# A change to a kernel

A Trainium2 kernel in raw Bass. Each change is traced through the code before it is run; then its result is given, and at the end why.

## The inputs

From the reference program:

~~~python
kernel_name = 'mk_macaron_d4_jaxref_r8_8a83c4'
~~~

The reference program's inputs, by name, type and shape:

~~~text
L0_attn_x: float32 [8, 512, 128]
L0_attn_Wqkv: float32 [384, 128]
L0_attn_bqkv: float32 [384]
L0_attn_Wr: float32 [257, 8]
L0_attn_br: float32 [257]
L0_ffn_gate_w: float32 [8, 128]
L0_ffn_experts_gate_up: float32 [8, 352, 128]
L0_ffn_experts_down: float32 [8, 128, 176]
L0_ffn_shared_gate_w: float32 [352, 128]
L0_ffn_shared_up_w: float32 [352, 128]
L0_ffn_shared_down_w: float32 [128, 352]
L0_ffn_shared_expert_gate_w: float32 [1, 128]
L1_attn_Wq: float32 [128, 128]
L1_attn_Wk: float32 [128, 128]
L1_attn_Wv: float32 [128, 1024]
L1_attn_Wo: float32 [1024, 128]
L1_ffn_in_proj_w: float32 [384, 128]
L1_ffn_in_proj_b: float32 [384]
L1_ffn_out_w: float32 [128, 128]
L1_ffn_out_b: float32 [128]
L1_ffn_ln1_g: float32 [128]
L1_ffn_ln1_b: float32 [128]
L1_ffn_router_w: float32 [8, 128]
L1_ffn_router_b: float32 [8]
L1_ffn_w1: float32 [8, 128, 128]
L1_ffn_b1: float32 [8, 128]
L1_ffn_w2: float32 [8, 128, 128]
L1_ffn_b2: float32 [8, 128]
L1_ffn_ln2_g: float32 [128]
L1_ffn_ln2_b: float32 [128]
L2_attn_Wq: float32 [128, 128]
L2_attn_Wv: float32 [128, 128]
L2_attn_Wc: float32 [128, 128]
L2_attn_Wp1: float32 [128, 128]
L2_attn_Wp2: float32 [128, 128]
L2_attn_identity: float32 [128]
L2_ffn_router_w: float32 [8, 128]
L2_ffn_expert_fc: float32 [8, 128, 512]
L2_ffn_expert_proj: float32 [8, 128, 512]
L3_attn_Wq: float32 [16, 8, 128]
L3_attn_bq: float32 [16, 8]
L3_attn_Wk: float32 [16, 8, 128]
L3_attn_bk: float32 [16, 8]
L3_attn_Wv: float32 [16, 8, 128]
L3_attn_bv: float32 [16, 8]
L3_attn_Wo: float32 [128, 128]
L3_attn_bo: float32 [128]
L3_ffn_router_w: float32 [64, 128]
L3_ffn_w_gate: float32 [64, 128, 96]
L3_ffn_w_up: float32 [64, 128, 96]
L3_ffn_w_down: float32 [64, 96, 128]
L3_ffn_ws_gate_up: float32 [128, 192]
L3_ffn_ws_down: float32 [96, 128]
~~~

## The kernel

This version passes the check below. Parts that the changes do not touch are left out, as marked.

~~~python
import numpy as np
import concourse.bass as bass
from concourse import mybir
from contextlib import ExitStack
F32 = mybir.dt.float32
BF16 = mybir.dt.bfloat16
U32 = mybir.dt.uint32
I32 = mybir.dt.int32
ALU = mybir.AluOpType
ACT = mybir.ActivationFunctionType
AX = mybir.AxisListType
NB, T, D = 8, 512, 128
N = NB * T
TILES = T // 128
HEADS, HD = 16, 8
# ... lines 16 to 18 left out
        self.sem, self.base = sem, base
# ... lines 20 to 22 left out
    count = 0
# ... lines 24 to 30 left out
    def sb(self, name, shape, dt=F32):
        return self.ctx.enter_context(self.nc.sbuf_tensor(f"{self.name}_{name}", shape, dt))
    def ps(self, name, shape=(128, 512), dt=F32):
        return self.ctx.enter_context(self.nc.psum_tensor(f"{self.name}_{name}", list(shape), dt))
    def sem(self, name):
        s = self.ctx.enter_context(self.nc.semaphore(f"{self.name}_{name}"))
        self.sems.append(s)
        return s
# ... lines 39 to 61 left out
        src = v[bass.ds(b * TILES + k, 1)]
# ... lines 63 to 69 left out
        dst = v[bass.ds(b * TILES + k, 1)]
# ... lines 71 to 74 left out
def bc(ap, n):
    return ap.unsqueeze(2).to_broadcast([ap.shape[0], ap.shape[1], n])
def prep(nc, name, W, src, xnt, xn=None, permuted=False, affine=None, route=None, eps=1e-5):
    with Stage(nc, name) as st:
        xt = st.sb("xt", [128, 2, TILES, D])
# ... lines 80 to 86 left out
        ident = st.sb("ident", [128, 128])
# ... lines 88 to 91 left out
        kind = route and route["kind"]
        if route:
# ... lines 94 to 96 left out
            AT = NB * TILES
# ... lines 98 to 101 left out
            mx = st.sb("mx", [128, AT])
            ex = st.sb("ex", [128, AT, E])
            sm = st.sb("sm", [128, AT])
            ri = st.sb("ri", [128, AT])
# ... lines 106 to 116 left out
            parts = st.sb("parts", [128, AT, G * R])
            gT = st.sb("gT", [G * R, NB, T])
        const_in = st.sem("const_in")
        x_in = [st.sem(f"x_in{s}") for s in range(2)]
# ... lines 121 to 141 left out
            def _(sp):
                sp.dma_start(ident[:], W["ident"]).then_inc(const_in, 16)
                if affine:
                    for j in range(2):
                        sp.dma_start(gb[:, j, :], W[affine[j]].to_broadcast([128, D])).then_inc(const_in, 16)
                if route:
                    sp.dma_start(wr[:], W[route["w"]]).then_inc(const_in, 16)
                    sp.dma_start(rb[:], W[route["b"]].to_broadcast([128, R])).then_inc(const_in, 16)
                    sp.dma_start(iota[:], W["iota8"][:, 0:E].unsqueeze(1).to_broadcast([128, AT, E])).then_inc(const_in, 16)
                with sp.Fori(0, NB // 2) as i:
                    for s in range(2):
                        b = i * 2 + s
                        sp.wait_ge(x_free, b + 1)
                        load_tiles(sp, xt[:, s], src, b, permuted, x_in[s])
# ... lines 156 to 179 left out
                def link(ins, done=0):
                    STEPS[0] += 1
                    ins.then_inc(dve, 1)
                    v.wait_ge(dve, done + STEPS[0])
                    v.sem_inc(paced, 1)
# ... lines 185 to 319 left out
def moe(nc, name, W, kind, X, xnt, table, hn=None, permuted=False):
    F = {"L0": 1760, "L1": 1024, "L2": 4096}[kind]
    C = -(-F // 128)
    rows = [min(128, F - 128 * c) for c in range(C)]
    GR = 27 if kind == "L0" else 8
    NS = 8 if kind == "L2" else C
# ... lines 326 to 330 left out
        xT = st.sb("xT", [128, 2, T])
        xt = st.sb("xt", [128, 2, TILES, D])
        xo = st.sb("xo", [128, 2, TILES, D])
# ... lines 334 to 340 left out
        psO = [st.ps(f"psO{i}") for i in range(2)]
# ... lines 342 to 357 left out
        const_in = st.sem("const_in")
        sel_cast = st.sem("sel_cast")
        x_in = [st.sem(f"x_in{s}") for s in range(2)]
# ... lines 361 to 369 left out
        out_done = st.sem("out_done")
        stored = [st.pool_dma_sem(64 * (NB // 2)) for s in range(2)]
# ... lines 372 to 402 left out
            def _(pool):
                if kind == "L1":
                    pool.memset(half[:], -0.5).then_inc(half_set, 1)
                    pool.wait_ge(half_set, 1)
                pool.sem_inc(sum_free, 2)
                with pool.Fori(0, NB // 2) as i:
                    for s in range(2):
                        b = i * 2 + s
                        if kind == "L1":
                            pool.wait_ge(var_done, b + 1)
                            pool.tensor_tensor(rstd[:], vare[:], half[:], ALU.pow).then_inc(rstd_done, 1)
                        pool.wait_ge(out_done, b + 1)
                        store_tiles(pool, X, xo[:, s], b, permuted, stored[s].sem)
                for s in range(2):
                    stored[s].wait(pool, 64 * (NB // 2))
# ... lines 418 to 520 left out
                    def link(ins):
                        STEPS[0] += 1
                        ins.then_inc(dve, 1)
                        v.wait_ge(dve, i * PER + STEPS[0])
                        v.sem_inc(paced, 1)
# ... lines 526 to 587 left out
def attention(nc, name, W, kind, xnt, S, X, out):
    key = {"rel": "A0", "block": "A1", "causal": "A2", "plain": "A3"}[kind]
    DV = 64 if kind == "causal" else HD
    VW = HEADS * DV
# ... lines 592 to 595 left out
    U = TILES * 4 if block_kind else TILES * HEADS
    PERT = U // TILES
    OB = 2 if kind == "causal" else 1
    OT = VW // 128
# ... lines 600 to 603 left out
    split = kind in ("plain", "causal")
    BUF = 2 if ahead else 1
    between = [u for u in range(12, U) if (u - 12) % 16 < 9][:QK + NV] if ahead else []
    with Stage(nc, name) as st:
        ident = st.sb("ident", [128, 128])
        wq = st.sb("wq", [128, 4, 128])
        wk = st.sb("wk", [128, 4, 128])
        bq = st.sb("bq", [128, 4])
        bk = st.sb("bk", [128, 4])
        wv = st.sb("wv", [128, VW])
        xT = st.sb("xT", [128, 2, T])
        xt = st.sb("xt", [128, 2, TILES, D])
        q = st.sb("q", [128, BUF, 4, 4, T], BF16 if split else F32)
        if split:
            kA = st.sb("kA", [128, BUF, 4, T], BF16)
            kB = st.sb("kB", [128, BUF, 4, T], BF16)
            staged = st.sb("staged", [128, 8, T])
            whole = st.sb("whole", [128, 4, T], BF16)
# ... lines 622 to 624 left out
            rest = st.sb("rest", [128, 2, T])
            second = st.sb("second", [128, 2, T], BF16)
            keys_split = st.sem("keys_split")
            dve_step = st.sem("dve_step")
# ... lines 629 to 631 left out
            pool_step = st.sem("pool_step")
            bias_scaled = st.sem("bias_scaled")
# ... lines 634 to 637 left out
            va = st.sb("va", [128, BUF, TILES, VW])
        else:
            va = st.sb("va", [128, BUF, TILES, HEADS, 32])
            oU = st.sb("oU", [128, 2, T])
        p = st.sb("p", [128, 4, T])
        pT = st.sb("pT", [128, 3, T])
        nm = st.sb("nm", [128, 4, 4])
        rs = st.sb("rs", [128, TILES, HEADS])
        ri = st.sb("ri", [128, 2, HEADS])
        o = st.sb("o", [128, 2, VW])
        xo = st.sb("xo", [128, 2, TILES, D])
# ... lines 649 to 651 left out
        psO = [st.ps("psO", [128, 512 * OB])] if wide else [st.ps(f"psO{i}") for i in range(2)]
        if added:
            t = st.sb("t", [128, 4, T])
        if kind in ("causal", "block"):
            mask = st.sb("mask", [128, T])
        if block_kind:
            ident16 = st.sb("ident16", [128, 128], BF16)
# ... lines 659 to 666 left out
            bv = st.sb("bv", [128, VW])
        if projected:
            wo = st.sb("wo", [128, OT, D])
            oT = st.sb("oT", [128, 2, VW])
            if kind != "causal":
                bo = st.sb("bo", [128, D])
        const_in = st.sem("const_in")
        x_in = [st.sem(f"x_in{s}") for s in range(2)]
# ... lines 675 to 681 left out
        scores_ready = st.sem("scores_ready")
        added_done = st.sem("added_done")
        max_done = st.sem("max_done")
        probs_done = st.sem("probs_done")
        turned = st.sem("turned")
# ... lines 687 to 692 left out
        tile_scaled = st.sem("tile_scaled")
# ... lines 694 to 696 left out
        out_done = st.sem("out_done")
        stored = [st.pool_dma_sem(64 * (NB // 2)) for s in range(2)]
# ... lines 699 to 702 left out
        NCN = 6 + (kind in ("causal", "block")) + (kind == "rel") + (kind != "causal") + split + projected + (
            projected and kind != "causal")
# ... lines 705 to 709 left out
            def link(ins):
                STEPS[0] += 1
                ins.then_inc(step, 1)
                eng.wait_ge(step, STEPS[1] + STEPS[0])
                eng.sem_inc(paced, 1)
# ... lines 715 to 732 left out
        with nc.Block() as block:
            @block.sync
            def _(sp):
                def const(dst, src):
                    sp.dma_start(dst, src).then_inc(const_in, 16)
# ... lines 738 to 757 left out
                def load_x(b, s):
                    sp.wait_ge(in_free, b + 1)
                    sp.dma_start(xT[:, s], xnt[:, bass.ds(b * T, T)]).then_inc(x_in[s], 16)
# ... lines 761 to 984 left out
            def _(a):
# ... lines 986 to 989 left out
                def take(b, s, j):
# ... lines 991 to 993 left out
                    if split and j < QK:
# ... lines 995 to 1000 left out
                        a.activation(taken[:, j], psP[j % 2][:], ACT.Identity, bias=bias_n[:, j:j + 1],
                                     scale=slots[:, 0:1] if j < 4 else scale_n[:, 0:1]).then_inc(staged_done, 1)
# ... lines 1003 to 1010 left out
                def pair(i, last):
                    for s in range(2):
# ... lines 1013 to 1017 left out
                        for u in range(U):
# ... lines 1019 to 1022 left out
                            src = t[:, u % 4] if added else psS[u % 2][:]
# ... lines 1024 to 1028 left out
                            else:
                                L = width(it)
                                ins = a.activation(p[:, u % 4, 0:L], src[:, 0:L], ACT.Exp, bias=nm[:, u % 4, 0:1],
                                                   scale=-1.0, accum_out=rs[:, it, h:h + 1])
# ... lines 1033 to 1042 left out
            def _(v):
# ... lines 1044 to 1082 left out
                def pair(i, last):
                    STEPS = [0]
                    def link(ins):
                        STEPS[0] += 1
                        ins.then_inc(dve, 1)
                        v.wait_ge(dve, i * PER + STEPS[0])
                    for s in range(2):
# ... lines 1090 to 1125 left out
                        def scale_tile(it):
                            n = b * TILES + it
                            if wide:
                                v.wait_ge(tile_done, n + 1)
                                O = psO[0][:, 0:VW].rearrange("p (h d) -> p h d", h=HEADS)
                            else:
                                v.wait_ge(tile_turned, n + 1)
                                O = psP[1][:].rearrange("p (h d) -> p h d", h=HEADS)[:, :, 0:HD]
                            link(v.reciprocal(ri[:, it % 2], rs[:, it]))
                            dst = o[:, it % 2].rearrange("p (h d) -> p h d", h=HEADS)
                            v.tensor_tensor(dst, O, bc(ri[:, it % 2], DV), ALU.mult).then_inc(tile_scaled, 1)
                            if kind == "rel":
                                v.wait_ge(res_in[s], i * 64 + 64)
                                stored[s].wait(v, i * 64)
                                v.wait_ge(tile_scaled, n + 1 + 1)
                                v.tensor_tensor(xo[:, s, it], o[:, it % 2], xt[:, s, it], ALU.add).then_inc(out_done, 1)
# ... lines 1142 to 1148 left out
                        def finish_tile(it):
# ... lines 1150 to 1152 left out
                            stored[s].wait(v, i * 64)
                            if kind == "causal":
                                v.tensor_tensor(xo[:, s, it], psP[0][:, 0:D], xt[:, s, it], ALU.add).then_inc(out_done, 1)
                            else:
                                link(v.tensor_tensor(xo[:, s, it], psP[0][:, 0:D], bo[:], ALU.add))
                                v.tensor_tensor(xo[:, s, it], xo[:, s, it], xt[:, s, it], ALU.add).then_inc(out_done, 1)
# ... lines 1159 to 1173 left out
                        v.wait_ge(out_done, b * TILES + TILES + 1)
                        v.sem_inc(res_free, 1)
                    assert STEPS[0] == PER, (STEPS[0], PER)
                if ahead:
                    for j in range(QK + NV):
                        take(0, 0, j)
                if split:
                    STEPS = [0, 0]
                    for j in range(4, 8):
                        split_block(v, 1, dve_step, keys_split, 0, 0, j, STEPS)
# ... lines 1184 to 1189 stand in the diff
    with Stage(nc, name) as st:
        ident = st.sb("ident", [128, 128])
        ones = st.sb("ones", [128, 128])
        w0 = st.sb("w0", [128, 2, 2, 128])
        x = st.sb("x", [128, 2, 2, 128])
        a = st.sb("a", [128, 2, 128])
        b_ = st.sb("b", [128, 2, 128])
# ... lines 1197 to 1199 left out
        rows = st.sb("rows", [128, 2])
# ... lines 1201 to 1204 left out
        psX = [st.ps(f"psX{m}", [128, 2, 256]) for m in range(2)]
        const_in = st.sem("const_in")
# ... lines 1207 to 1218 left out
        stored = st.sem("stored")
        with nc.Block() as block:
            @block.sync
            def _(sp):
                sp.dma_start(ident[:], W["ident"]).then_inc(const_in, 16)
                for m in range(2):
                    for t in range(2):
                        sp.dma_start(w0[:, m, t], W["P_w"][2 * m + t]).then_inc(const_in, 16)
                sp.wait_ge(x_ready, 2 * (1 + GROW + SETTLE))
                for m in range(2):
                    sp.dma_start(PT[m], x[:, m, 1]).then_inc(stored, 16)
                sp.wait_ge(stored, 32)
            @block.gpsimd
            def _(pool):
                pool.memset(half[:], -0.5)
                pool.memset(ones[:], 1.0).then_inc(ones_set, 1)
                pool.wait_ge(ones_set, 1)
                pool.wait_ge(total_copied, 1)
                pool.tensor_tensor(inv[:], tot[:], half[:], ALU.pow).then_inc(inv_done, 1)
# ... lines 1238 to 1259 left out
            def _(s_):
                s_.wait_ge(total_ready, 1)
                s_.copy(tot[:], psA[0][:, 0, 0:2]).then_inc(total_copied, 1)
# ... lines 1263 to 1295 left out
def scan_attention(nc, name, W, xnt, X, PT):
    LEVELS = 9
    size = [513] + [256 >> k for k in range(LEVELS)]
    with Stage(nc, name) as st:
        wq = st.sb("wq", [128, 128])
        wv = st.sb("wv", [128, 128])
# ... lines 1302 to 1306 left out
        xT = st.sb("xT", [128, 2, T])
# ... lines 1308 to 1315 left out
        xt = st.sb("xt", [128, 2, TILES, D])
        xo = st.sb("xo", [128, 2, TILES, D])
# ... lines 1318 to 1322 left out
        def add(left, right, out, m, need):
# ... lines 1324 to 1342 left out
        const_in = st.sem("const_in")
        eps_set = st.sem("eps_set")
        x_in = [st.sem(f"x_in{s}") for s in range(2)]
# ... lines 1346 to 1361 left out
        out_done = st.sem("out_done")
        out_free = st.sem("out_free")
        stored = [st.pool_dma_sem(64 * (NB // 2)) for s in range(2)]
# ... lines 1365 to 1385 left out
            def _(pool):
                pool.memset(eps[:], 1e-8).then_inc(eps_set, 1)
                with pool.Fori(0, NB // 2) as i:
                    for s in range(2):
                        b = i * 2 + s
                        pool.wait_ge(out_done, b + 1)
                        store_tiles(pool, X, xo[:, s], b, False, stored[s].sem)
                for s in range(2):
                    stored[s].wait(pool, 64 * (NB // 2))
# ... lines 1395 to 1494 left out
EX, FX, CAP = 64, 96, 64
# ... lines 1496 to 1498 left out
        ident = st.sb("ident", [128, 128])
# ... lines 1500 to 1504 left out
        xT = st.sb("xT", [128, 2, T])
        xt = st.sb("xt", [128, 2, TILES, D])
        xo = st.sb("xo", [128, 2, TILES, D])
        lg = st.sb("lg", [128, TILES, EX])
        mx = st.sb("mx", [128, TILES])
        ex = st.sb("ex", [128, TILES, EX])
        sm = st.sb("sm", [128, TILES])
        ri = st.sb("ri", [128, TILES])
# ... lines 1513 to 1528 left out
        psO = st.ps("psO")
        const_in = st.sem("const_in")
        x_in = [st.sem(f"x_in{s}") for s in range(2)]
# ... lines 1532 to 1543 left out
        out_done = st.sem("out_done")
        stored = [st.pool_dma_sem(64 * (NB // 2)) for s in range(2)]
# ... lines 1546 to 1569 left out
            def _(pool):
                wide = XW[0:N, D:ROWX].rearrange("(g p) c -> g p c", p=128)
                with pool.Fori(0, NB // 2) as i:
                    for s in range(2):
                        b = i * 2 + s
                        pool.wait_ge(chosen, b + 1)
                        for k in range(TILES):
                            pool.dma_start(wide[bass.ds(b * TILES + k, 1)].rearrange("o p c -> (o p) c"),
                                           wt[:, s, k]).then_inc(w_stored[s].sem, 16)
                        pool.wait_ge(out_done, b + 1 + 1)
                        store_tiles(pool, X[0:N], xo[:, s], b, False, stored[s].sem)
                for s in range(2):
                    stored[s].wait(pool, 64 * (NB // 2))
                    w_stored[s].wait(pool, 64 * (NB // 2))
# ... lines 1584 to 1608 left out
            def _(a):
                with a.Fori(0, NB // 2) as i:
                    for s in range(2):
                        b = i * 2 + s
                        a.wait_ge(shifted, b + 1)
                        a.activation(ex[:], lg[:], ACT.Exp).then_inc(exps_done, 1)
                        a.wait_ge(shared_ready, b + 1)
                        a.activation(sg[:], psG[0:FX], ACT.Silu).then_inc(silu_done, 1)
# ... lines 1617 to 1625 left out
                    def link(ins):
                        STEPS[0] += 1
                        ins.then_inc(dve, 1)
                        v.wait_ge(dve, i * PER + STEPS[0])
                        v.sem_inc(paced, 1)
# ... lines 1631 to 1682 left out
def experts64(nc, name, W, XW, X, SLOT):
    with Stage(nc, name) as st:
        ident = st.sb("ident", [128, 128])
# ... lines 1686 to 1690 left out
        wv = st.sb("wv", [CAP, 2])
# ... lines 1692 to 1697 left out
        const_in = st.sem("const_in")
# ... lines 1699 to 1701 left out
        turned = st.sem("turned")
# ... lines 1703 to 1712 left out
        with nc.Block() as block:
            @block.sync
            def _(sp):
                sp.dma_start(ident[:], W["ident"]).then_inc(const_in, 16)
                with sp.Fori(0, EX // 4) as i:
                    for s in range(4):
                        e = i * 4 + s
                        sp.wait_ge(earlier_added, e + 1)
                        sp.dma_start(idx[:, s], SLOT[bass.ds(e, 1)].rearrange("o c -> c o")).then_inc(idx_in[s], 16)
                        sp.wait_ge(down_done, e + 1)
                        sp.dma_start(wgu[:, s], W["L3_wgu"][:, bass.ds(e, 1)].rearrange("p o a f -> p (o a) f")).then_inc(w_in[s], 16)
                        sp.dma_start(wd[:, s], W["L3_wd"][bass.ds(e, 1)].rearrange("o f d -> (o f) d")).then_inc(w_in[s], 16)
            @block.gpsimd
            def _(pool):
                def gather(k, n):
                    pool.wait_ge(idx_in[k], n * 16 + 16)
                    pool.wait_ge(turned, n * 4 + k + 3)
                    pool.wait_ge(picked, n * 4 + k + 1)
                    pool.sem_inc(paced, 1)
                    pool.indirect_dma_start(out=xg[:, k], out_offset=None, in_=XW,
                                            in_offset=bass.IndirectOffsetOnAxis(ap=idx[:, k], axis=0)
                                            ).then_inc(gathered[k % 2].sem, 16)
                def add(k, e):
# ... lines 1736 to 1769 left out
            def _(a):
                with a.Fori(0, EX // 4) as i:
                    for s in range(4):
                        e = i * 4 + s
                        a.wait_ge(up_done, e + 1)
                        a.activation(sg[:, s % 2], psH[s % 2][0:FX, 0:CAP], ACT.Silu).then_inc(silu_done, 1)
# ... lines 1776 to 1794 left out
RW = 511
# ... lines 1796 to 1799 left out
def relative(nc, name, W, xnt, PR):
    U = TILES * HEADS
    def offsets(it):
        return {0: (127, 384), TILES - 1: (0, 384)}.get(it, (0, RW + 1))
    with Stage(nc, name) as st:
        wq = st.sb("wq", [128, 4, 128])
        bq = st.sb("bq", [128, 4])
        wrel = st.sb("wrel", [128, 4, RW + 1])
        xT = st.sb("xT", [128, 2, T])
# ... lines 1809 to 1811 left out
        psR = [st.ps(f"psR{i}") for i in range(4)]
        const_in = st.sem("const_in")
        x_in = [st.sem(f"x_in{s}") for s in range(2)]
# ... lines 1815 to 1820 left out
        with nc.Block() as block:
            @block.sync
            def _(sp):
# ... lines 1824 to 1826 left out
                with sp.Fori(0, NB // 2) as i:
                    for s in range(2):
# ... lines 1829 to 1831 left out
                        for u in range(U):
                            sp.wait_ge(rel_copied, b * U + u + 1 + 1)
                            dst = PR[bass.ds(b * U + u, 1), 0:128 * RW].rearrange("o (p w) -> (o p) w", w=RW)
# ... lines 1835 to 1865 left out
            def _(v):
                v.wait_ge(const_in, 48)
                with v.Fori(0, NB // 2) as i:
                    for s in range(2):
                        b = i * 2 + s
                        for m in range(4):
                            v.wait_ge(proj_done, b * 4 + m + 1)
                            v.tensor_scalar(q[:, m], psP[m % 2][:], bq[:, m:m + 1], None, ALU.add).then_inc(q_copied, 1)
            @block.scalar
            def _(a):
# ... lines 1876 to 1878 left out
                with a.Fori(0, NB // 2) as i:
                    for s in range(2):
                        b = i * 2 + s
                        for u in range(U):
# ... lines 1883 to 1888 left out
                            a.activation(rp[:, u % 4, 0:n], psR[u % 4][:, 0:n], ACT.Copy, scale=-1.0).then_inc(rel_copied, 1)
# ... lines 1890 to 1901 left out
def stage_L2_ffn(nc, W, X, S):
    prep(nc, "p2", W, X, S["XNT"], route=dict(ROUTES["L2"], w="L2_router", b="L2_router_b", table=S["GT"]))
    moe(nc, "m2", W, "L2", X, S["XNT"], S["GT"])
def stage_L0_attn(nc, W, X, S):
    prep(nc, "p4", W, X, S["XNT"])
    relative(nc, "r0", W, S["XNT"], S["PR"])
    attention(nc, "a0", W, "rel", S["XNT"], S, X, X)
def stage_L1_attn(nc, W, X, S):
    prep(nc, "p3", W, X, S["XNT"])
    attention(nc, "a2", W, "causal", S["XNT"], S, X, X)
def stage_L2_attn(nc, W, X, S):
    polar(nc, "po", W, S["PT"])
    prep(nc, "p6", W, X, S["XNT"])
# ... lines 1915 to 1921 stand in the diff
    experts64(nc, "e3", W, S["XW"], S["Xfull"], S["SLOT"])
STAGES = [stage_L0_ffn, stage_L0_attn, stage_L0_ffn, stage_L1_ffn, stage_L1_attn, stage_L1_ffn,
          stage_L2_ffn, stage_L2_attn, stage_L2_ffn, stage_L3_ffn, stage_L3_attn, stage_L3_ffn]
def copy_dram(nc, name, dst, src, n):
    with Stage(nc, name) as st:
        done = st.sem("done")
        with nc.Block() as block:
            @block.sync
            def _(sp):
                sp.dma_start(dst, src).then_inc(done, 16)
                sp.wait_ge(done, 16)
def copy_in(nc, X, x):
    part = N // 4
    with Stage(nc, "cin") as st:
        with nc.Block() as block:
            @block.gpsimd
            def _(pool):
                for j in range(4):
                    pool.dma_start(X[j * part:(j + 1) * part], x[j * part:(j + 1) * part]).then_inc(Stage.pool_dma[j], 16)
                for j in range(4):
                    pool.wait_ge(Stage.pool_dma[j], 16)
def program(nc, W, out, stages):
    full = nc.dram_tensor("X", [N + CAP, D], F32).ap()
    X = full[0:N]
    S = {
        "Xfull": full,
        "XW": nc.dram_tensor("XW", [N + CAP, ROWX], F32).ap(),
        "SLOT": nc.dram_tensor("SLOT", [EX, CAP], I32).ap(),
        "PT": nc.dram_tensor("PT", [2, 128, 128], F32).ap(),
        "XNT": nc.dram_tensor("XNT", [D, N], F32).ap(),
        "XN": nc.dram_tensor("XN", [N, D], F32).ap(),
        "H": nc.dram_tensor("H", [N, D], F32).ap(),
        "Y": nc.dram_tensor("Y", [N, D], F32).ap(),
        "PR": nc.dram_tensor("PR", [NB * TILES * HEADS, 128 * RW + 128], F32).ap(),
        "GT": nc.dram_tensor("GT", [27, N], F32).ap(),
    }
    with ExitStack() as ctx:
        Stage.count = 0
        Stage.pool_dma_count = [16] * 4
        Stage.pool_dma = [ctx.enter_context(nc.semaphore(f"pool_dma{j}")) for j in range(4)]
# ... lines 1962 to 1965 left out
def layout(inputs):
    f = np.float32
    I = {k: np.asarray(v) for k, v in inputs.items()}
# ... lines 1969 to 1997 left out
    p1, p2 = I["L2_attn_Wp1"], I["L2_attn_Wp2"]
# ... lines 1999 to 2008 left out
    def heads4(rows, cols=None):
# ... lines 2010 to 2014 left out
    def bias4(rows, one=0.0):
# ... lines 2016 to 2023 left out
        for slot in range(1, 4):
# ... lines 2025 to 2050 left out
    w["A1_wv"], w["A1_bv"] = a1[2].reshape(128, D).T, b1[2].reshape(1, 128)
    w["A1_wo"], w["A1_bo"] = I["L1_ffn_out_w"].T, I["L1_ffn_out_b"].reshape(1, D)
    token = np.arange(128)
    apart = (token[:, None] % 16 != token[None] % 16)
    w["A1_mask"] = np.tile(np.where(apart, f(BIG), f(0)), (1, 4)).astype(f)
    w["A2_wq"] = heads4(I["L1_attn_Wq"].T.reshape(HEADS, HD, D))
    w["A2_wk"] = heads4(I["L1_attn_Wk"].T.reshape(HEADS, HD, D))
    w["A2_bq"] = w["A2_bk"] = bias4(zero)
    w["A2_wv"], w["A2_wo"] = I["L1_attn_Wv"], I["L1_attn_Wo"]
    w["A2_mask"] = np.concatenate([np.zeros((128, 384), f), np.where(token[None] > token[:, None], f(BIG), f(0))], 1)
    w["A3_wq"], w["A3_wk"] = heads4(I["L3_attn_Wq"]), heads4(I["L3_attn_Wk"])
    w["A3_bq"], w["A3_bk"] = bias4(I["L3_attn_bq"]), bias4(I["L3_attn_bk"])
    w["A3_wv"], w["A3_bv"] = I["L3_attn_Wv"].reshape(128, D).T, I["L3_attn_bv"].reshape(1, 128)
# ... lines 2064 to 2069 stand in the diff
    import concourse.bacc as _bacc
    from concourse.bass_utils import run_bass_kernel_spmd as _run
    nc = _bacc.Bacc("TRN2", target_bir_lowering=False, num_devices=1)
    arrays, W = {}, {}
    for name, a in layout(inputs).items():
        arrays[f"in_{name}_dram"] = a
        W[name] = nc.dram_tensor(f"in_{name}_dram", a.shape, mybir.dt.from_np(a.dtype), kind="ExternalInput").ap()
    out = nc.dram_tensor("out_0_dram", [N, D], F32, kind="ExternalOutput").ap()
    program(nc, W, out, STAGES)
    r = _run(nc, [arrays], core_ids=[0])
    return r.results[0]["out_0_dram"].reshape(NB, T, D)
~~~

## The check

Each version is built for the chip and then run in the instruction-level simulator with its race detector on. The run must end, and the outputs must be finite and agree with the reference within bounds. A version can fail by a data race, a semaphore race, a deadlock, NaN or inf, wrong values, a read of memory that it has not written, or a refusal by the build. The simulator fills memory that was never written with NaN and refuses most reads of bytes that still belong to an earlier tile.

## Change 1, to the kernel above

~~~diff
--- before.py
+++ after.py
@@ -1184,6 +1184,419 @@
                 with v.Fori(0, NB // 2 - 1) as i:
                     pair(i, False)
                 pair(NB // 2 - 1, True)
+def heads_attention(nc, name, W, key, xnt, X):
+    LEAD, BEHIND = 7, 2
+    SLOTS = 16
+    NS = NB * SLOTS
+    RING = 3
+    PTB = 4
+    TASK = {0: "q", 1: "k", 2: "m", 3: "v", 4: "t", 5: "t", 6: "m", 7: "t", 8: "t", 9: "o", 10: "m", 11: "y", 14: "m"}
+    def task(n):
+        i = n % SLOTS
+        b = n // SLOTS
+        kind = TASK.get(i)
+        if kind in ("q", "k", "v"):
+            return (kind, b + 1, 0) if 0 <= b + 1 < NB else None
+        if kind == "m":
+            G = (n + 2) // 4
+            return (kind, G, 0) if 0 <= G < NB * 4 else None
+        if kind in ("t", "o", "y"):
+            return (kind, b - 1, {4: 0, 5: 1, 7: 2, 8: 3}.get(i, 0)) if 0 <= b - 1 < NB else None
+        return None
+    FIRST, LAST = -SLOTS, NS + SLOTS
+    def uses(n):
+        return counted[n - FIRST]
+    counted = [0]
+    for n in range(FIRST, LAST):
+        counted.append(counted[-1] + (task(n) is not None))
+    both = NS - LEAD
+    def ring(n, what, pair):
+        if n < 0:
+            return 2 * (n + LEAD) + pair
+        if n < both:
+            return 2 * LEAD + 4 * n + (2 if what == "T" else 0) + pair
+        return 2 * LEAD + 4 * both + 2 * (n - both) + pair
+    with Stage(nc, name) as st:
+        ident = st.sb("ident", [128, 128])
+        ident16 = st.sb("ident16", [128, 128], BF16)
+        wq = st.sb("wq", [128, 128])
+        wk = st.sb("wk", [128, 128])
+        bq = st.sb("bq", [128, 1])
+        bk = st.sb("bk", [128, 1])
+        bks = st.sb("bks", [128, 1])
+        wv = st.sb("wv", [128, 128])
+        bv = st.sb("bv", [128, TILES, 128])
+        wo = st.sb("wo", [128, D])
+        bo = st.sb("bo", [128, TILES, D])
+        rows = st.sb("rows", [128, 2])
+        xT = st.sb("xT", [128, 2, T])
+        xt = st.sb("xt", [128, 2, TILES, D])
+        xo = st.sb("xo", [128, 2, TILES, D])
+        whole = st.sb("whole", [128, 2, T])
+        rest = st.sb("rest", [128, 2, T])
+        parts = st.sb("parts", [128, 6, T], BF16)
+        qA = st.sb("qA", [128, 2, 4, T], BF16)
+        kA = st.sb("kA", [128, 2, 4, T], BF16)
+        kB = st.sb("kB", [128, 2, 4, T], BF16)
+        qB = st.sb("qB", [128, 2, T], BF16)
+        mx = st.sb("mx", [128, 2, TILES, 4])
+        mr = st.sb("mr", [128, 2, TILES, 4])
+        mz = st.sb("mz", [128, 2, TILES, 4, 32], BF16)
+        va = st.sb("va", [128, 2, TILES, HEADS, 32])
+        pT = st.sb("pT", [128, PTB, 4, T])
+        oU = st.sb("oU", [128, 2, 4, T])
+        ri = st.sb("ri", [128, 2, HEADS])
+        o = st.sb("o", [128, TILES, 128])
+        oT = st.sb("oT", [128, T])
+        psR = [st.ps(f"psR{r}", [128, 2, T]) for r in range(RING)]
+        psO = st.ps("psO")
+        psX = st.ps("psX")
+        const_in = st.sem("const_in")
+        filled = st.sem("filled")
+        bias_scaled = st.sem("bias_scaled")
+        xT_in = [st.sem(f"xT_in{s}") for s in range(2)]
+        x_in = [st.sem(f"x_in{s}") for s in range(2)]
+        x_biased = st.sem("x_biased")
+        misc_ready = st.sem("misc_ready")
+        misc_free = st.sem("misc_free")
+        whole_done = st.sem("whole_done")
+        parts_done = st.sem("parts_done")
+        pool_step = st.sem("pool_step")
+        spread = [st.sem(f"spread{s}") for s in range(2)]
+        scores_ready = st.sem("scores_ready")
+        max_done = st.sem("max_done")
+        rows_ready = st.sem("rows_ready")
+        queries_ready = st.sem("queries_ready")
+        values_ready = st.sem("values_ready")
+        turned_ready = st.sem("turned_ready")
+        exp_done = st.sem("exp_done")
+        values_done = st.sem("values_done")
+        heads_out = st.sem("heads_out")
+        dve_step = st.sem("dve_step")
+        tile_scaled = st.sem("tile_scaled")
+        out_turned = st.sem("out_turned")
+        out_done = st.sem("out_done")
+        stored = [st.sem(f"stored{s}") for s in range(2)]
+        NCN = 10
+        with nc.Block() as block:
+            @block.sync
+            def _(sp):
+                def const(dst, src):
+                    sp.dma_start(dst, src).then_inc(const_in, 16)
+                const(ident[:], W["ident"])
+                const(wq[:], W[f"{key}_wqc"])
+                const(wk[:], W[f"{key}_wkc"])
+                const(bq[:], W[f"{key}_bqc"])
+                const(bk[:], W[f"{key}_bkc"])
+                const(wv[:], W[f"{key}_wv"])
+                const(bv[:], W[f"{key}_bv"].unsqueeze(1).to_broadcast([128, TILES, 128]))
+                const(wo[:], W[f"{key}_wo"])
+                const(bo[:], W[f"{key}_bo"].unsqueeze(1).to_broadcast([128, TILES, D]))
+                const(rows[:], W["rows"])
+                def load_x(b):
+                    if b >= 2:
+                        sp.wait_ge(misc_ready, uses((b - 3) * SLOTS + 3) + 1)
+                    sp.dma_start(xT[:, b % 2], xnt[:, b * T:(b + 1) * T]).then_inc(xT_in[b % 2], 16)
+                def load_residual(b):
+                    if b >= 2:
+                        sp.wait_ge(out_done, b - 1)
+                    sp.dma_start(xt[:, b % 2], X[b * T:(b + 1) * T].rearrange("(k p) d -> p k d", p=128)
+                                 ).then_inc(x_in[b % 2], 16)
+                def spread_parts(b):
+                    s = b % 2
+                    sp.wait_ge(filled, 1)
+                    if b >= 2:
+                        sp.wait_ge(turned_ready, 2 * ((b - 1) * SLOTS))
+                        sp.wait_ge(queries_ready, (b - 1) * 4)
+                    sp.wait_ge(parts_done, 2 * b + 1)
+                    for g in range(4):
+                        src = parts[32 * g:32 * g + 32]
+                        for slot, part in enumerate((0, 1, 2, 0)):
+                            r = 32 * g + 8 * slot
+                            sp.dma_start(qA[r:r + 8, s], src[:, part]).then_inc(spread[s], 16)
+                    sp.wait_ge(parts_done, 2 * b + 2)
+                    for g in range(4):
+                        src = parts[32 * g:32 * g + 32]
+                        for slot, part in enumerate((3, 3, 3, 4)):
+                            r = 32 * g + 8 * slot
+                            sp.dma_start(kA[r:r + 8, s], src[:, part]).then_inc(spread[s], 16)
+                        for slot, part in enumerate((5, 4)):
+                            r = 32 * g + 8 * slot
+                            sp.dma_start(kB[r:r + 8, s], src[:, part]).then_inc(spread[s], 16)
+                def store(b):
+                    sp.wait_ge(out_done, b + 1)
+                    sp.dma_start(X[b * T:(b + 1) * T].rearrange("(k p) d -> p k d", p=128), xo[:, b % 2]
+                                 ).then_inc(stored[b % 2], 16)
+                load_x(0)
+                load_x(1)
+                load_residual(0)
+                load_residual(1)
+                for b in range(NB):
+                    spread_parts(b)
+                    if b + 2 < NB:
+                        load_x(b + 2)
+                    if b >= 2:
+                        store(b - 2)
+                        load_residual(b)
+                for b in range(NB - 2, NB):
+                    store(b)
+                for s in range(2):
+                    sp.wait_ge(stored[s], 16 * (NB // 2))
+            @block.gpsimd
+            def _(pool):
+                pool.memset(mz[:].rearrange("p a k g r -> p (a k g r)"), 0.0).then_inc(pool_step, 1)
+                pool.wait_ge(pool_step, 1)
+                steps = [1]
+                def link(ins):
+                    steps[0] += 1
+                    ins.then_inc(pool_step, 1)
+                    pool.wait_ge(pool_step, steps[0])
+                def split(b, w):
+                    pool.wait_ge(whole_done, 2 * b + w + 1)
+                    if b >= 1:
+                        pool.wait_ge(spread[(b - 1) % 2], 16 * 40 * ((b - 1) // 2 + 1))
+                    y, r = whole[:, w], rest[:, w]
+                    p1, p2, p3 = (parts[:, 3 * w + j] for j in range(3))
+                    link(pool.tensor_copy(p1, y))
+                    link(pool.tensor_tensor(r, y, p1, ALU.subtract))
+                    link(pool.tensor_copy(p2, r))
+                    pool.tensor_tensor(p3, r, p2, ALU.subtract).then_inc(parts_done, 1)
+                def row_parts(G):
+                    a = G % 2
+                    pool.wait_ge(max_done, 8 * G + 8)
+                    if G >= 2:
+                        pool.wait_ge(misc_ready, uses(4 * (G - 2) - 2) + 1)
+                    z = [mz[:, a, :, :, 16 + j] for j in range(3)]
+                    link(pool.tensor_copy(z[0], mx[:, a]))
+                    link(pool.tensor_tensor(mr[:, a], mx[:, a], z[0], ALU.subtract))
+                    link(pool.tensor_copy(z[1], mr[:, a]))
+                    pool.tensor_tensor(z[2], mr[:, a], z[1], ALU.subtract).then_inc(rows_ready, 1)
+                def bias_residual(b):
+                    pool.wait_ge(x_in[b % 2], 16 * (b // 2 + 1))
+                    pool.tensor_tensor(xt[:, b % 2], xt[:, b % 2], bo[:], ALU.add).then_inc(x_biased, 1)
+                pool.wait_ge(const_in, 16 * NCN)
+                for n in range(FIRST, LAST):
+                    i = n % SLOTS
+                    if task(n) and task(n)[0] in ("q", "k"):
+                        split(task(n)[1], 0 if task(n)[0] == "q" else 1)
+                    G = (n + 4) // 4
+                    if n % 4 == 0 and 0 <= G < NB * 4:
+                        row_parts(G)
+                    if task(n) and task(n)[0] == "o":
+                        bias_residual(task(n)[1])
+            @block.tensor
+            def _(pe):
+                pe.wait_ge(const_in, 16 * NCN)
+                used = {}
+                def ring_free(x):
+                    if x >= RING:
+                        what, count = used[x - RING]
+                        pe.wait_ge(max_done if what == "S" else exp_done, count)
+                def scores(n, pair):
+                    u = n + LEAD
+                    b, m, it = u // 16, u % 16 // 4, u % 4
+                    x = ring(n, "S", pair)
+                    ring_free(x)
+                    used[x] = "S", 2 * u + pair + 1
+                    if u % 16 == 0 and pair == 0:
+                        pe.wait_ge(spread[b % 2], 16 * 40 * (b // 2 + 1))
+                    for e in range(2):
+                        r = 32 * (2 * pair + e)
+                        pe.matmul(psR[x % RING][:, e], qA[r:r + 32, b % 2, m, it * 128:(it + 1) * 128],
+                                  kA[r:r + 32, b % 2, m], start=True, stop=False)
+                    for e in range(2):
+                        r = 32 * (2 * pair + e)
+                        ins = pe.matmul(psR[x % RING][:, e], qA[r:r + 16, b % 2, m, it * 128:(it + 1) * 128],
+                                        kB[r:r + 16, b % 2, m], start=False, stop=True)
+                    ins.then_inc(scores_ready, 1)
+                def turned(n, pair):
+                    b, m, j = n // 16, n % 16 // 4, n % 4
+                    x = ring(n, "T", pair)
+                    ring_free(x)
+                    used[x] = "T", 2 * n + pair + 1
+                    if j == 0 and pair == 0:
+                        pe.wait_ge(queries_ready, n // 4 + 1)
+                    for e in range(2):
+                        r = 32 * (2 * pair + e)
+                        pe.matmul(psR[x % RING][:, e], kA[r:r + 32, b % 2, m, j * 128:(j + 1) * 128],
+                                  qA[r:r + 32, b % 2, m], start=True, stop=False)
+                    for e in range(2):
+                        r = 32 * (2 * pair + e)
+                        ins = pe.matmul(psR[x % RING][:, e], kB[r:r + 32, b % 2, m, j * 128:(j + 1) * 128],
+                                        qB[r:r + 32, n // 4 % 2], start=False, stop=True)
+                    ins.then_inc(turned_ready, 1)
+                def values(n):
+                    b, m, j = n // 16, n % 16 // 4, n % 4
+                    pe.wait_ge(exp_done, 2 * n + 2)
+                    if j == 0:
+                        if n >= 4:
+                            pe.wait_ge(heads_out, n // 4)
+                        if m == 0:
+                            pe.wait_ge(values_ready, b + 1)
+                    for g in range(4):
+                        ins = pe.matmul(psO[32 * g:32 * g + 32], va[:, b % 2, j, 4 * m + g], pT[:, n % PTB, g],
+                                        start=(j == 0), stop=(j == 3))
+                    ins.then_inc(values_done, 1)
+                def misc(n):
+                    kind, a, it = task(n)
+                    if uses(n):
+                        pe.wait_ge(misc_free, uses(n))
+                    if kind in ("q", "k"):
+                        pe.wait_ge(xT_in[a % 2], 16 * (a // 2 + 1))
+                        ins = pe.matmul(psX[:], (wq if kind == "q" else wk)[:], xT[:, a % 2], start=True, stop=True)
+                    elif kind == "v":
+                        for k in range(TILES):
+                            ins = pe.matmul(psX[:, k * 128:(k + 1) * 128], xT[:, a % 2, k * 128:(k + 1) * 128], wv[:],
+                                            start=True, stop=True)
+                    elif kind == "m":
+                        pe.wait_ge(rows_ready, a + 1)
+                        for k in range(TILES):
+                            ins = pe.matmul(psX[:, k * 128:(k + 1) * 128], mz[:, a % 2, k].rearrange("p g r -> p (g r)"),
+                                            ident16[:], start=True, stop=True)
+                    elif kind == "t":
+                        pe.wait_ge(heads_out, 4 * a + 4)
+                        for m in range(4):
+                            ins = pe.transpose(psX[:, m * 128:(m + 1) * 128], oU[:, a % 2, m, it * 128:(it + 1) * 128],
+                                               ident[:])
+                    elif kind == "o":
+                        pe.wait_ge(tile_scaled, 4 * a + 4)
+                        for k in range(TILES):
+                            ins = pe.transpose(psX[:, k * 128:(k + 1) * 128], o[:, k], ident[:])
+                    else:
+                        pe.wait_ge(out_turned, a + 1)
+                        for k in range(TILES):
+                            ins = pe.matmul(psX[:, k * 128:(k + 1) * 128], oT[:, k * 128:(k + 1) * 128], wo[:],
+                                            start=True, stop=True)
+                    ins.then_inc(misc_ready, 1)
+                for n in range(FIRST, LAST):
+                    if 0 <= n + LEAD < NS:
+                        scores(n, 0)
+                        scores(n, 1)
+                    if 0 <= n < NS:
+                        turned(n, 0)
+                    if 0 <= n - BEHIND < NS:
+                        values(n - BEHIND)
+                    if task(n):
+                        misc(n)
+                    if 0 <= n < NS:
+                        turned(n, 1)
+            @block.scalar
+            def _(a_):
+                a_.wait_ge(const_in, 16 * NCN)
+                a_.mul(bks[:], bk[:], HD ** -0.5).then_inc(bias_scaled, 1)
+                a_.wait_ge(bias_scaled, 1)
+                def probabilities(n, pair):
+                    x = ring(n, "T", pair)
+                    a_.wait_ge(turned_ready, 2 * n + pair + 1)
+                    if n >= PTB:
+                        a_.wait_ge(values_done, n - PTB + 1)
+                    a_.activation(pT[:, n % PTB, 2 * pair:2 * pair + 2], psR[x % RING][:], ACT.Exp).then_inc(exp_done, 1)
+                def misc(n):
+                    kind, c, it = task(n)
+                    if kind == "q" or kind == "k":
+                        a_.wait_ge(misc_ready, uses(n) + 1)
+                        w = 0 if kind == "q" else 1
+                        if c >= 1:
+                            a_.wait_ge(parts_done, 2 * c - 1 + w)
+                        if w == 0:
+                            ins = a_.activation(whole[:, 0], psX[:], ACT.Identity, bias=bq[:, 0:1])
+                        else:
+                            ins = a_.activation(whole[:, 1], psX[:], ACT.Identity, bias=bks[:, 0:1], scale=HD ** -0.5)
+                        ins.then_inc(whole_done, 1)
+                        a_.wait_ge(whole_done, 2 * c + w + 1)
+                        a_.sem_inc(misc_free, 1)
+                    elif kind == "o":
+                        a_.wait_ge(misc_ready, uses(n) + 1)
+                        if c >= 1:
+                            a_.wait_ge(misc_ready, uses((c) * SLOTS + 11) + 1)
+                        a_.copy(oT[:], psX[:]).then_inc(out_turned, 1)
+                        a_.wait_ge(out_turned, c + 1)
+                        a_.sem_inc(misc_free, 1)
+                def gather(n):
+                    b, m = n // 16, n % 16 // 4
+                    a_.wait_ge(values_done, n + 1)
+                    if b >= 2:
+                        a_.wait_ge(tile_scaled, 4 * (b - 1))
+                    a_.copy(oU[:, b % 2, m], psO[:]).then_inc(heads_out, 1)
+                for n in range(FIRST, LAST):
+                    if 0 <= n < NS:
+                        probabilities(n, 0)
+                    if 0 <= n - BEHIND < NS and (n - BEHIND) % 4 == 3:
+                        gather(n - BEHIND)
+                    if task(n):
+                        misc(n)
+                    if 0 <= n < NS:
+                        probabilities(n, 1)
+            @block.vector
+            def _(v):
+                v.wait_ge(const_in, 16 * NCN)
+                v.memset(kB[:].rearrange("p s m t -> p (s m t)"), 0.0).then_inc(dve_step, 1)
+                v.wait_ge(dve_step, 1)
+                v.tensor_scalar(kB[:].rearrange("p s m t -> p (s m t)"), kB[:].rearrange("p s m t -> p (s m t)"),
+                                rows[:, 0:1], None, ALU.add).then_inc(dve_step, 1)
+                v.memset(va[:].rearrange("p s k h c -> p (s k h c)"), 0.0).then_inc(dve_step, 1)
+                v.wait_ge(dve_step, 3)
+                v.memset(va[:, :, :, :, HD:HD + 1].rearrange("p s k h c -> p (s k h) c"), 1.0).then_inc(dve_step, 1)
+                v.tensor_copy(ident16[:], ident[:]).then_inc(dve_step, 1)
+                v.wait_ge(dve_step, 5)
+                v.sem_inc(filled, 1)
+                steps = [5]
+                def link(ins):
+                    steps[0] += 1
+                    ins.then_inc(dve_step, 1)
+                    v.wait_ge(dve_step, steps[0])
+                def highest(n, pair):
+                    u = n + LEAD
+                    x = ring(n, "S", pair)
+                    v.wait_ge(scores_ready, 2 * u + pair + 1)
+                    if u // 4 >= 2 and u % 4 == 0 and pair == 0:
+                        v.wait_ge(rows_ready, u // 4 - 1)
+                    v.tensor_reduce(mx[:, u // 4 % 2, u % 4, 2 * pair:2 * pair + 2], psR[x % RING][:], AX.X, ALU.max,
+                                    negate=True).then_inc(max_done, 1)
+                def misc(n):
+                    kind, a, it = task(n)
+                    if kind in ("q", "k", "o"):
+                        return
+                    v.wait_ge(misc_ready, uses(n) + 1)
+                    if kind == "m":
+                        b, m = a // 4, a % 4
+                        if a >= 2:
+                            v.wait_ge(turned_ready, 8 * (a - 1))
+                        v.scalar_tensor_tensor(out=qB[:, a % 2], in0=qA[:, b % 2, m], scalar=rows[:, 1:2], in1=psX[:],
+                                               op0=ALU.mult, op1=ALU.add).then_inc(queries_ready, 1)
+                        v.wait_ge(queries_ready, a + 1)
+                        v.sem_inc(misc_free, 1)
+                    elif kind == "v":
+                        if a >= 2:
+                            v.wait_ge(values_done, 16 * (a - 1))
+                        v.tensor_tensor(va[:, a % 2, :, :, 0:HD].rearrange("p k h c -> p (k h) c"),
+                                        psX[:].rearrange("p (x c) -> p x c", c=HD),
+                                        bv[:].rearrange("p k (h c) -> p (k h) c", h=HEADS), ALU.add).then_inc(values_ready, 1)
+                        v.wait_ge(values_ready, a + 1)
+                        v.sem_inc(misc_free, 1)
+                    elif kind == "t":
+                        O = psX[:].rearrange("p (h c) -> p h c", c=32)
+                        link(v.reciprocal(ri[:, it % 2], O[:, :, HD]))
+                        if a >= 1:
+                            v.wait_ge(out_turned, a)
+                        v.tensor_tensor(o[:, it].rearrange("p (h c) -> p h c", h=HEADS), O[:, :, 0:HD],
+                                        bc(ri[:, it % 2], HD), ALU.mult).then_inc(tile_scaled, 1)
+                        v.wait_ge(tile_scaled, 4 * a + it + 1)
+                        v.sem_inc(misc_free, 1)
+                    else:
+                        v.wait_ge(x_biased, a + 1)
+                        if a >= 2:
+                            v.wait_ge(stored[a % 2], 16 * (a // 2))
+                        v.tensor_tensor(xo[:, a % 2], psX[:].rearrange("p (k d) -> p k d", k=TILES), xt[:, a % 2],
+                                        ALU.add).then_inc(out_done, 1)
+                        v.wait_ge(out_done, a + 1)
+                        v.sem_inc(misc_free, 1)
+                for n in range(FIRST, LAST):
+                    if 0 <= n + LEAD < NS:
+                        highest(n, 0)
+                        highest(n, 1)
+                    if task(n):
+                        misc(n)
 QUINTIC, CUBIC = (3.4445, -4.7750, 2.0315), (1.5, -0.5, 0.0)
 GROW, SETTLE = 16, 8
 def polar(nc, name, W, PT):
@@ -1915,7 +2328,7 @@
     scan_attention(nc, "sc", W, S["XNT"], X, S["PT"])
 def stage_L3_attn(nc, W, X, S):
     prep(nc, "p5", W, X, S["XNT"])
-    attention(nc, "a3", W, "plain", S["XNT"], S, X, X)
+    heads_attention(nc, "a3", W, "A3", S["XNT"], X)
 def stage_L3_ffn(nc, W, X, S):
     prep(nc, "p7", W, X, S["XNT"], xn=S["XW"][0:N, 0:D])
     route64(nc, "r3", W, S["XNT"], S["XW"], S["Xfull"], S["SLOT"])
@@ -2064,6 +2477,15 @@
     for key in ("A2", "A3"):
         for part in ("wq", "wk", "bq", "bk"):
             w[f"{key}_{part}"] = slots4(w[f"{key}_{part}"])
+    rows = np.zeros((128, 2), f)
+    for g in range(4):
+        rows[32 * g + 16:32 * g + 19, 0] = 1
+        rows[32 * g:32 * g + 16, 1] = 1
+    w["rows"] = rows
+    def compact(rows):
+        return np.asarray(rows).reshape(4, 4, HD, -1).transpose(1, 2, 0, 3).reshape(128, -1)
+    w["A3_wqc"], w["A3_wkc"] = compact(I["L3_attn_Wq"]).T, compact(I["L3_attn_Wk"]).T
+    w["A3_bqc"], w["A3_bkc"] = compact(I["L3_attn_bq"]), compact(I["L3_attn_bk"])
     w["A3_wo"], w["A3_bo"] = I["L3_attn_Wo"].T, I["L3_attn_bo"].reshape(1, D)
     return {k: np.ascontiguousarray(v) for k, v in w.items()}
 def kernel(**inputs):
~~~

### Trace

1. Hunks in order.
 - Hunk 1 adds `heads_attention`: an unrolled schedule over n = -16..143, three two-bank slots `psR`, the banks `psO` and `psX`, new SBUF tensors and 31 semaphores.
 - Hunk 2 makes stage L3 attention call it with key "A3".
 - Hunk 3 adds `rows`, `A3_wqc`, `A3_wkc`, `A3_bqc` and `A3_bkc` to the inputs.

2. Space. Each `psR` is [128,2,512] fp32, 4 KiB or two banks. Three take six, and `psO` and `psX` bring it to eight of eight. Large SBUF tensors in KiB: pT 32, va 16, oU 16, qA/kA/kB 24, parts 6, xT/xt/xo/whole/rest 20, qB 2, mz 2, o/oT/bv/bo 8, constants about 3. That is near 129 of about 208, so it closes.

3. Ring indices. `ring(-7,"S",0)` = 0 and `ring(-1,"S",1)` = 13. At n=0, S gives 14,15 and T gives 16,17. At n=120, T pair 1 gives 497. At n=121 only T remains and starts at 14+484 = 498. PE issues scores 0, scores 1, turned 0, turned 1, the same order. `ring_free(x)` waits for the reader of x-3: S by `max_done` 2u+pair+1, T by `exp_done` 2n+pair+1. Each count matches its reader's order, so no slot is rewritten early.

4. Do two row tiles meet in one bank? Pair 0 uses rows 0 and 32 in banks e=0 and e=1 of its slot; pair 1 uses 64 and 96 in another slot. The second, `start=False`, matmul on each bank uses the same r, hence the same row tile. Each bank holds one accumulation group. `psO` uses four column quadrants of one bank, which the Trainium skill (PSUM) treats as separate zero regions. Closed.

5. `psX` handshake. PE waits `misc_free >= uses(n)`, and one engine frees each use after waiting on its own completion. ACT frees q, k, o; DVE frees v, m, t, y. Can two increments race? Use k+1 is issued only after k frees, so the increments form a chain. The first uses are n=-16 (q0), -15 (k0), -13 (v0), -2 (m0); the last are n=137 (o7) and 139 (y7), below 144.

6. Maxima path. Group G's scores end at u=4G+3, so n=4G-4, and `max_done` is then 8G+8. Pool runs `row_parts(G)` at n=4G-4 with that wait. PE does m at 4G-2 after `rows_ready` G+1, DVE writes qB, and turned(4G,0) waits `queries_ready` G+1. G=0 gives -4, -2, 0; G=31 gives 120, 122, 124. Reuse: mz waits for m(G-2), mx for `rows_ready` G-1, qB for `turned_ready` 8(a-1), which covers group a-2.

7. Projection and spread. ACT rewrites `whole[:, w]` after `parts_done` 2c-1+w, exactly the split of c-1. Pool rewrites parts after `spread[(b-1)%2]` reaches 640*((b-1)//2+1). A batch issues 16+16+8 = 40 DMAs, 640 increments, so this is the full count. Could batch b+2 fill batch b's wait? It issues only after `turned_ready` 32(b+1) and `parts_done` 2b+5, past both waiters. qA, kA and kB of b-2 are protected by `turned_ready` 32(b-1) and `queries_ready` 4(b-1). The DMA skill's warning about a shared semaphore is met by waiting only for everything issued.

8. Is the SP order able to block? At b=2, SP waits for turned up to n=15 and split(2) from n=16,17. It then waits for v(2) at n=19 and y(0) at n=27. Scores of batch 2 begin at n=25 and need spread(2), already issued. Batch 3's spread is needed at n=41, after y(0). No cycle.

9. PE, ACT and Pool across n=0. PE turned(0,0) needs m0. ACT prob(0,0) follows, then ACT q1, which lets Pool do split(1,0) and then row_parts(1). DVE's u=8 at n=1 asks `rows_ready` 1, supplied at n=-4; u=12 at n=5 asks 2, supplied at n=0. Values(n-2) at slot n asks `exp_done` 2(n-2)+2, already produced. Gather(3) runs in ACT slot 5, and values(4) asks `heads_out` 1 in PE slot 6. Closed.

10. Output path. oU of b-2 is reused after `tile_scaled` 4(b-1). Batch a's four t tasks are at 16(a+1)+4,5,7,8. `o` waits `out_turned` a; oT waits for y(c-1) at n=16c+11. Both `uses` arguments match the task table. xo waits `stored` 16*(a//2). xt is loaded after `out_done` b-1, biased by Pool, read by DVE after `x_biased`. Loads of X precede that batch's store through the same chain.

11. Initial bytes. DVE clears kB, waits, adds `rows[:,0]` (ones in rows 16..18), clears va, waits 3, sets column 8 to 1, and raises `filled` after step 5. SP waits `filled` before writing kB rows 0..15. qA and kA receive all 32 rows per group. mz is cleared by Pool with a wait. ident16 precedes every `max_done`, which reaches PE through `rows_ready`.

12. Arithmetic. Slots give q1k1+q2k1+q3k1+q1k2 plus q1k3+q2k2. The turned product uses the same kA/qA and kB rows with qB = masked qA plus -max in three bf16 parts. `compact` puts head 4m+g, dimension d in row 32g+4d+m; the DMA flattens 32 rows into [8,4,T], giving partition d, index m. Transposed oU columns (m,g,c) give head 4m+g, and column 8 is the sum. k's scale is applied to product and bias. Consistent.

13. Operand legality. The spread DMA has dst [8,4,512] and src [32,512], equal element order and leading partitions on both sides. The Trainium skill does not say whether the builder wants equal shapes, though its rule for k speaks of each pattern's own dim. qB's instruction has one PSUM tensor, and so have the `t` and `y` instructions. No Pool instruction touches PSUM. Every matmul pairs equal dtypes, and K=16 starts at 0/32/64/96.

14. Same-engine hazards on Pool: split and row_parts link each step. The last writes to mr and parts are covered by the m(G-2) and spread waits. ri on DVE is covered by the `tile_scaled` wait. All hold.

15. Weighing. No fault is found. The riskiest new access is SP overwriting `qA`/`kB` for batch b while PE or DVE may read b-2; `sp.wait_ge(turned_ready, 2 * ((b - 1) * SLOTS))` with the `queries_ready` wait closes it. The remaining doubt is acceptance of the reshaping DMA. The forecast is a pass.

Verdict before the run: it passes the check (chance of passing: 80 in 100).

### Result

The version passed the check. It also gave the right result on a Trainium2 chip.

## Why change 1 passed

A near version deadlocked:

~~~text
DeadlockException: Deadlock detected!
simulate(): machine quiescent with 41 timeline(s) still parked — deadlock:
  core 0 I-45286: parked on SemWait { wait: SyncWait { sync_type: semaphore, id: 189, ant_name: Some("a3_30_out_done"), wait_mode: sem_ge_imm, wait_value: Some(1), wait_reg: None }, receive_overhead_ns: 0 }
  core 0 I-45660: parked on SemWait { wait: SyncWait { sync_type: semaphore, id: 128, ant_name: Some("a3_30_x_in0"), wait_mode: sem_ge_imm, wait_value: Some(32), wait_reg: None }, receive_overhead_ns: 35 }
[cut]
~~~

From that version to this one:

~~~diff
--- before.py
+++ after.py
@@ -1383,5 +1383,5 @@
                     if n % 4 == 0 and 0 <= G < NB * 4:
                         row_parts(G)
-                    if task(n) and task(n)[0] == "v":
+                    if task(n) and task(n)[0] == "o":
                         bias_residual(task(n)[1])
             @block.tensor
~~~

The fragile place is where Pool's residual bias sits in its queue. SP issues `load_residual(2)` only after `store(0)`, whose `sp.wait_ge(out_done, b + 1)` asks for 1. That count comes from y(0) at n=27.

In the near version `bias_residual` followed task "v". At n=19 `task(n)[1]` is 2, so Pool waited for `x_in0` >= 32 before row_parts(6) at n=20. PE's m task at n=22 needs `rows_ready` 7 from that row_parts, and PE must pass it to reach y(0). The cycle is Pool, PE, DVE, SP, Pool. The message prints both ends: a wait for `a3_30_out_done` at 1 and one for `a3_30_x_in0` at 32. Those it names; the links through PE and DVE are read from the code.

The passing line is `if task(n) and task(n)[0] == "o":`. It carries batch b - 1, so the bias of batch 2 comes at n=57, long after y(0), and two slots before its own y at n=59. For batch 7 it is n=137, while `load_residual(7)` needs y(5) at n=107.

The rule comes from the code: Pool runs its waits in program order, so a wait may not stand ahead of work that its own producer needs.

The trace in hindsight. Step 8 decided the SP side: it placed y(0) at n=27 and found `spread_parts(3)` behind it needed only at n=41. It did not set Pool's `x_in` wait against that chain. Steps 9 and 10 also left out the slot of `bias_residual`; step 10 says only "biased by Pool". So "No cycle" is right for this version but would have read the same for the near one.

Step 1 is false: "31 semaphores"; the printed list makes 30.

The result settles the doubt of step 13: the build accepted the spread DMAs from `[32, 512]` rows into `qA`, `kA` and `kB`, and the values agreed, on the chip as well.

To carry over. In a hand-unrolled schedule over several engines, place every wait on a DMA at its slot, together with what the issuing queue waits for before that DMA. Then check that no work behind the wait on the same engine is needed for it.
